# A change to a kernel

A Trainium2 kernel in Tile for eight cores. Each change is traced through the code before it is run; then its result is given, and at the end why.

## The inputs

From the reference program:

~~~python
kernel_name = 'mk_conv_attn_hybrid_d2_conv_nchw256_7828d5'
~~~

The reference program's inputs, by name, type and shape, before any split over the cores:

~~~text
x: bfloat16 [8, 256, 32, 32]
L0_conv_w_qkv: bfloat16 [256, 1536]
L0_conv_b_qkv: bfloat16 [1536]
L0_conv_w_out: bfloat16 [512, 256]
L0_conv_b_out: bfloat16 [256]
L1_attn_W: bfloat16 [256, 256]
L1_ffn_router_w: bfloat16 [8, 256]
L1_ffn_w1: bfloat16 [8, 256, 256]
L1_ffn_b1: bfloat16 [8, 256]
L1_ffn_w2: bfloat16 [8, 256, 256]
L1_ffn_b2: bfloat16 [8, 256]
~~~

## The kernel

This version passes the check below. Parts that the changes do not touch are left out, as marked.

~~~python
import concourse.bass as bass
import concourse.tile as tile
from concourse import mybir
from concourse.libnrt import PhysicalAddress, get_dma_mask_from_physical, logical_to_physical_core_id
F32 = mybir.dt.float32
BF16 = mybir.dt.bfloat16
ACTF = mybir.ActivationFunctionType
ALU = mybir.AluOpType
AX = mybir.AxisListType
GROUPS = [list(range(8))]
def input_shard_spec():
    return {"x": (("core_a", "core_b", "hbm"), None, None, None)}
def make_ident(nc, t):
    nc.gpsimd.memset(t, 0.0)
    nc.gpsimd.affine_select(
        out=t, in_=t, compare_op=ALU.not_equal, fill=1.0, base=0,
        pattern=[[-1, 128]], channel_multiplier=1,
    )
def kernel(tc, ins, outs):
# ... lines 20 to 28 left out
    with tc.tile_pool(name="const", bufs=1) as cp, \
         tc.tile_pool(name="ps", bufs=1, space=bass.MemoryType.PSUM) as pp:
        def big(n, dt=F32):
            return pp.tile([128, 4096 // (4 if dt == F32 else 2)], dt, name=n, tag="big", bufs=3)
        def mm(n, dt=F32):
            return pp.tile([128, 2048 // (4 if dt == F32 else 2)], dt, name=n, tag="mm", bufs=2)
        xT = cp.tile([128, 2, 1024], BF16, name="xT")
        wq = cp.tile([128, 2, 1536], BF16, name="wq")
        bq_st = cp.tile([128, 2, 64], BF16, name="bq_st")
        wz = cp.tile([128, 512], BF16, name="wz")
# ... lines 39 to 50 left out
        ident = cp.tile([128, 128], BF16, name="ident")
        make_ident(nc, ident[:])
        bv = cp.tile([128, 8, 64], BF16, name="bv")
        nc.gpsimd.dma_start(out=bv[:], in_=b_qkv.rearrange("(h t d) -> h t d", h=8, t=3)[:, 2, :].partition_broadcast(128))
        bo = cp.tile([128, 256], BF16, name="bo")
        nc.gpsimd.dma_start(out=bo[:], in_=b_out[:].partition_broadcast(128))
        wo = cp.tile([128, 8, 256], BF16, name="wo")
# ... lines 58 to 60 left out
        Wt = cp.tile([128, 2, 256], BF16, name="Wt")
        nc.sync.dma_start(out=Wt[:], in_=W.rearrange("(k p) d -> p k d", p=128))
        rb_st = cp.tile([128, 2, 256], BF16, name="rb_st")
# ... lines 64 to 66 left out
        b2t = cp.tile([128, 256], BF16, name="b2t")
        nc.gpsimd.memset(b2t[:], 0.0)
        nc.sync.dma_start(out=b2t[0:8, :], in_=b2[:])
        w1t = cp.tile([128, 8, 2, 256], BF16, name="w1t")
        w2t = cp.tile([128, 8, 2, 256], BF16, name="w2t")
        for e0 in range(0, 8, 2):
            nc.sync.dma_start(out=w1t[:, e0:e0 + 2], in_=w1[e0:e0 + 2].rearrange("e (k p) f -> p e k f", p=128))
            nc.sync.dma_start(out=w2t[:, e0:e0 + 2], in_=w2[e0:e0 + 2].rearrange("e (k p) f -> p e k f", p=128))
        neghalf = cp.tile([128, 8], F32, name="neghalf")
        nc.gpsimd.memset(neghalf[:], -0.5)
        rev = cp.tile([128, 4, 8], F32, name="rev")
        for e in range(8):
            nc.gpsimd.memset(rev[:, :, e:e + 1], float(8 - e))
        bqT = cp.tile([128, 24], F32, name="bqT")
        bq8 = cp.tile([128, 1], F32, name="bq8")
        rbT = cp.tile([128, 2, 2, 8], BF16, name="rbT")
        b1T = cp.tile([128, 2, 8], F32, name="b1T")
        ones = cp.tile([128, 128], F32, name="ones")
        nc.gpsimd.memset(ones[:], 1.0)
        half = cp.tile([128, 1], F32, name="half")
        nc.gpsimd.memset(half[:], 0.5)
        ibo = cp.tile([128, 128], BF16, name="ibo")
        nc.gpsimd.memset(ibo[:], 1.0 / 128)
# ... lines 90 to 100 stand in the diff
        k_sb = cp.tile([128, 8, 1024], BF16, name="k_sb")
        v_sb = cp.tile([128, 8, 512], BF16, name="v_sb")
        resT = cp.tile([128, 8, 512], BF16, name="resT")
        Z = cp.tile([128, 9, 8], F32, name="Z")
        shift = cp.tile([128, 1], F32, name="shift")
        sched = tc.manual_schedule(engines={PE, ACT, DVE, POOL})
        sched.__enter__()
        def proj_q(h, on_act=False):
            ps = mm("psq")
            for kc in range(2):
                for hf in range(2):
                    nc.tensor.matmul(ps[hf * 64:hf * 64 + 64, :], lhsT=wq5[:, kc, h, 0, :],
                                     rhs=xT[:, kc, hf * 512:hf * 512 + 512], start=kc == 0, stop=kc == 1)
            if on_act:
                nc.scalar.activation(out=q_sb[:, h, :], in_=ps[:], func=ACTF.Identity, bias=bq8[:], scale=0.125)
            else:
                nc.vector.tensor_scalar(out=q_sb[:, h, :], in0=ps[:], scalar1=bqT[:, 3 * h:3 * h + 1], scalar2=0.125, op0=ALU.add, op1=ALU.mult)
        def proj_k(h, hf):
            ps = mm("psk")
            for kc in range(2):
                for dup in range(2):
                    nc.tensor.matmul(ps[dup * 64:dup * 64 + 64, :], lhsT=wq5[:, kc, h, 1, :],
                                     rhs=xT[:, kc, hf * 512:hf * 512 + 512], start=kc == 0, stop=kc == 1)
            nc.vector.tensor_scalar(out=k_sb[:, h, hf * 512:hf * 512 + 512], in0=ps[:], scalar1=bqT[:, 3 * h + 1:3 * h + 2], scalar2=None, op0=ALU.add)
        def proj_v(jt):
            ps = mm("psv")
            for kc in range(2):
                nc.tensor.matmul(ps[:], lhsT=xT[:, kc, jt * 128:jt * 128 + 128], rhs=wq5[:, kc, :, 2, :], start=kc == 0, stop=kc == 1)
            nc.vector.tensor_tensor(out=v_sb[:, jt, :], in0=ps[:], in1=bv[:].rearrange("p h d -> p (h d)"), op=ALU.add)
        osum = {}
        def obank(c):
            t = osum[c // 2]
            o = (c % 2) * 256
            return (t[:, o:o + 256], t[:, 512 + o:512 + o + 256])
        def opre_a(p):
            t = osum[p] = big("osum")
            for hf in range(2):
                nc.tensor.matmul(t[:, hf * 512:hf * 512 + 512], lhsT=ibo[:], rhs=bo[:].unsqueeze(1).to_broadcast([128, 2, 256]), start=True, stop=False, skip_group_check=True)
        def opre_b(p):
            for c in (2 * p, 2 * p + 1):
                for hf in range(2):
                    nt = hf * 4 + c
                    for kc in range(2):
                        nc.tensor.matmul(obank(c)[hf][:, kc * 128:kc * 128 + 128], lhsT=xT[:, kc, nt * 128:nt * 128 + 128], rhs=ident[:], start=False, stop=False, skip_group_check=True)
        def oheads(p, hs):
            for c in (2 * p, 2 * p + 1):
                for h in hs:
                    for hf in range(2):
                        nc.tensor.matmul(obank(c)[hf], lhsT=resT[hf * 64:hf * 64 + 64, h, c * 128:c * 128 + 128], rhs=wo[hf * 64:hf * 64 + 64, h, :],
                                         start=False, stop=h == H - 1, skip_group_check=True)
        with tc.tile_pool(name="P", bufs=2) as Pp, tc.tile_pool(name="sm", bufs=2) as sp:
            wps = mm("warm")
            for i in range(10):
                nc.tensor.matmul(wps[:], lhsT=wz[:, 0:128], rhs=wz[:], start=True, stop=True)
            tp = mm("tp", BF16)
            nc.tensor.transpose(tp[:, 0:128], bq_st[:].rearrange("p a d -> p (a d)"), ident[:])
            nc.vector.tensor_copy(bqT[:], tp[:, 0:24])
            nc.vector.tensor_scalar(out=bq8[:], in0=bqT[:, 0:1], scalar1=0.125, scalar2=None, op0=ALU.mult)
            Ps, pvs, sct = {}, {}, {}
            zjunk = sp.tile([128, 512], BF16, name="zjunk", bufs=1)
            by_dve = lambda h, jt: 1 <= h <= 6 and jt in (1, 2, 3, 4)
            def qk(s):
# ... lines 163 to 165 left out
                ps = sct[s] = big("pss")
                for hf in range(2):
                    nc.tensor.matmul(ps[:, hf * 512:hf * 512 + 512], lhsT=k_sb[hf * 64:hf * 64 + 64, h, jt * 128:jt * 128 + 128],
                                     rhs=q_sb[hf * 64:hf * 64 + 64, h, :], start=True, stop=True)
# ... lines 170 to 173 left out
            def zsum(s):
                h, jt = divmod(s, 8)
                if by_dve(h, jt):
                    nc.vector.tensor_tensor_reduce(out=zjunk[:], in0=Ps[h][:, jt, 0:512], in1=Ps[h][:, jt, 512:1024], scale=1.0, scalar=0.0,
                                                   op0=ALU.add, op1=ALU.add, accum_out=Z[:, h, jt:jt + 1])
            def pv_scale(h):
                rz = sp.tile([128, 8], F32, name="rz")
                nc.vector.reciprocal(rz[:], Z[:, h, :])
                vs = sp.tile([128, 8, 64], BF16, name="vs")
                nc.vector.tensor_tensor(out=vs[:], in0=v_sb[:, :, h * 64:h * 64 + 64], in1=rz[:].unsqueeze(2).to_broadcast([128, 8, 64]), op=ALU.mult)
                pvs[h] = [vs, None]
            def pv_mm(h, jt, src=None):
                vs = pvs[h][0]
                if jt == 0:
                    pvs[h][1] = mm("pspv")
                acc = pvs[h][1]
                P = src if src is not None else Ps[h]
                for hf in range(2):
                    nc.tensor.matmul(acc[hf * 64:hf * 64 + 64, :], lhsT=vs[:, jt, :], rhs=P[:, jt, hf * 512:hf * 512 + 512],
# ... lines 193 to 197 left out
            def pv_few(h, j0, j1):
                if j0 == 0:
                    pvs[h] = [sp.tile([128, 8, 64], BF16, name="vs"), None]
                vs, n = pvs[h][0], j1 - j0
                rz = sp.tile([128, 8], F32, name="rz")
                nc.vector.reciprocal(rz[:, 0:n], Z[:, h, j0:j1])
                nc.vector.tensor_tensor(out=vs[:, j0:j1], in0=v_sb[:, j0:j1, h * 64:h * 64 + 64], in1=rz[:, 0:n].unsqueeze(2).to_broadcast([128, n, 64]), op=ALU.mult)
# ... lines 205 to 207 left out
            def l1_shift(step):
                if step == 0:
                    sq = sp.tile([128, 512], F32, name="sq", bufs=1)
# ... lines 211 to 213 left out
                if step == 1:
                    ssq = shf["ssq"] = sp.tile([128, 1], F32, name="ssq")
                    nc.vector.tensor_reduce(out=ssq[:], in_=shf["sq"][:], axis=AX.X, op=ALU.add)
                if step == 2:
                    ps = mm("pssq")
                    nc.tensor.matmul(ps[:, 0:1], lhsT=ones[:], rhs=shf["ssq"][:], start=True, stop=True)
                    tot = sp.tile([128, 1], F32, name="tot")
                    nc.vector.tensor_copy(tot[:], ps[:, 0:1])
                    root = sp.tile([128, 1], F32, name="root")
                    nc.gpsimd.tensor_tensor(out=root[:], in0=tot[:], in1=half[:], op=ALU.pow)
                    nc.gpsimd.tensor_scalar(out=shift[:], in0=root[:], scalar1=-3.2, scalar2=0.0, op0=ALU.mult, op1=ALU.add)
            def stage_small():
                tp = mm("tps", BF16)
                for i in range(2):
                    for k in range(2):
                        j = i * 2 + k
                        nc.tensor.transpose(tp[:, j * 128:j * 128 + 128], rb_st[:, i, k * 128:k * 128 + 128], ident[:])
                tpv = tp[:, 0:512].rearrange("p (i k e) -> p i k e", i=2, k=2)
# ... lines 232 to 295 left out
                        pv_few(7, 4, 5)
                    if jt == 7:
                        pv_few(7, 5, 6)
                        oheads(0, [6])
                        pv_few(7, 6, 7)
                        pv_few(7, 7, 8)
                        pv_out(7, parts=2)
                        opre_a(1)
                        oheads(0, [7])
                        opre_b(1)
                        oheads(1, range(8))
        lp = tc.alloc_tile_pool(name="late", bufs=1, reuse_waits="tile")
        t1 = lp.tile([128, 8, 256], F32, name="t1")
        t2 = t1
        xn = lp.tile([128, 8, 258], BF16, name="xn")
# ... lines 311 to 317 stand in the diff
        rs1 = lp.tile([128, 8], F32, name="rs1")
        nm1 = lp.tile([128, 8], F32, name="nm1")
        st2 = lp.tile([128, 8, 2], F32, name="st2")
        rs2 = lp.tile([128, 8], F32, name="rs2")
        nm2 = lp.tile([128, 8], F32, name="nm2")
        RZ = lp.tile([128, 8], F32, name="RZ")
# ... lines 324 to 332 stand in the diff
                ve = sp.tile([128, 2], F32, name="ve")
                nc.vector.tensor_scalar(out=ve[:], in0=st[:, sl, 1], scalar1=eps, scalar2=None, op0=ALU.add)
                nc.gpsimd.tensor_tensor(out=rs[:, sl], in0=ve[:], in1=neghalf[:, 0:2], op=ALU.pow)
            def negmean(st, rs, nm, sl):
                nc.vector.scalar_tensor_tensor(out=nm[:, sl], in0=st[:, sl, 0], scalar=-1.0, in1=rs[:, sl], op0=ALU.mult, op1=ALU.mult)
            def norm_a(dst, src, nm, rs, nt):
                nc.scalar.activation(out=dst, in_=src, func=ACTF.Identity, bias=nm[:, nt:nt + 1], scale=rs[:, nt:nt + 1])
            def norm_v(dst, src, st, rs, nt):
                nc.vector.tensor_scalar(out=dst, in0=src, scalar1=st[:, nt, 0:1], scalar2=rs[:, nt:nt + 1], op0=ALU.subtract, op1=ALU.mult)
            def pos(nt):
                return (nt % 4) * 2 + nt // 4
            def nat(j):
                return (j % 2) * 4 + j // 2
            def stats2(srcs, st, nts):
                b6 = [sp.tile([128, 6], F32, name="b6") for _ in srcs]
                for t, src in zip(b6, srcs):
                    nc.vector.bn_stats(t[:], src)
                for t, nt in zip(b6, nts):
                    nc.vector.bn_aggr(st[:, nt, :], t[:])
            def mid(fast):
                cs = lambda c: slice(c, 8, 4)
                tps, zps = {}, {}
                zps[0] = big("zpa")
                def warm(t, n):
# ... lines 357 to 367 stand in the diff
                    for hf in range(2):
                        for k in range(2):
                            nc.tensor.transpose(tps[c][:, (k * 2 + hf) * 128:(k * 2 + hf) * 128 + 128], xn[:, hf * 4 + c, k * 128:k * 128 + 128], ident[:])
                def xevac(c):
                    nc.vector.tensor_copy(xnT[:, :, c * 256:c * 256 + 256], tps[c][:, 0:512].rearrange("p (k n) -> p k n", k=2))
                def zproj(c):
                    zp = zps[c // 2][:, (c % 2) * 512:(c % 2) * 512 + 512]
                    for d in range(2):
                        for k in range(2):
                            nc.tensor.matmul(zp[:, d * 256:d * 256 + 256], lhsT=Wt[:, k, d * 128:d * 128 + 128], rhs=xnT[:, k, c * 256:c * 256 + 256], start=k == 0 and d == 0, stop=k == 1 and d == 1, skip_group_check=True)
                def zevac(c, act):
                    zp = zps[c // 2][:, (c % 2) * 512:(c % 2) * 512 + 512]
                    o, i = zT[:, :, c * 256:c * 256 + 256], zp.rearrange("p (d n) -> p d n", d=2)
                    if act:
# ... lines 382 to 427 stand in the diff
                for i in range(2):
                    j = 2 * mp + i
                    for k in range(2):
                        nc.tensor.matmul(S[:, i * 512:i * 512 + 512], lhsT=zT[:, k, j * 128:j * 128 + 128], rhs=xnT[:, k, h * 512:h * 512 + 512], start=k == 0, stop=k == 1)
            def s_exp(mp, h):
                nc.scalar.activation(out=PT[:, 2 * mp:2 * mp + 2, h * 512:h * 512 + 512], in_=ss[mp, h][:].rearrange("p (i n) -> p i n", i=2), func=ACTF.Exp, bias=shift[:])
# ... lines 434 to 458 stand in the diff
                if fast:
                    s_all(1, 1)
                y_mm(0, [3])
                if fast:
                    s_all(2, 1)
                    s_all(3, 1)
            def y_out(n0):
                for nt in (n0, n0 + 1):
                    nc.vector.reciprocal(RZ[:, nt:nt + 1], ys[nt][:, 256:257])
                    nc.vector.scalar_tensor_tensor(out=t2[:, nt, :], in0=ys[nt][:, 0:256], scalar=RZ[:, nt:nt + 1], in1=t1[:, nt, :], op0=ALU.mult, op1=ALU.add)
            def y_stats(n0):
                nts = (n0, n0 + 1)
# ... lines 471 to 484 stand in the diff
                        nc.tensor.transpose(tp[:, (k * 2 + i) * 128:(k * 2 + i) * 128 + 128], xbs[GT[g][i0 + i]][:, k * 128:k * 128 + 128], ident[:])
                o, s = xn2T[g][:, :, i0 * 128:i0 * 128 + 256], tp[:, 0:512].rearrange("p (k n) -> p k n", k=2)
                if act:
                    nc.scalar.copy(out=o, in_=s)
                else:
                    nc.vector.tensor_copy(o, s)
            B3 = [128, 4, 8]
            def bc(t):
                return t.unsqueeze(2).to_broadcast(B3)
            rt = {}
            def router_a(g):
                ps = big("psl")
                for i in range(4):
                    for k in range(2):
                        nc.tensor.matmul(ps[:, i * 8:i * 8 + 8], lhsT=xn2T[g][:, k, i * 128:i * 128 + 128], rhs=rbT[:, 0, k, :], start=(i == 0 and k == 0), stop=(i == 3 and k == 1), skip_group_check=True)
                psv = ps[:, 0:32].rearrange("p (t e) -> p t e", t=4)
                m4 = sp.tile([128, 4], F32, name="m4")
                d = sp.tile(B3, F32, name="d")
                nc.vector.tensor_reduce(out=m4[:], in_=psv, axis=AX.X, op=ALU.max)
                nc.vector.tensor_tensor(out=d[:], in0=psv, in1=bc(m4[:]), op=ALU.subtract)
                rt[g] = d
            def router_b(g):
                d = rt[g]
                th = sp.tile(B3, F32, name="th")
                nc.scalar.activation(out=th[:], in_=d[:], func=ACTF.Tanh, scale=0.5)
                key = sp.tile(B3, F32, name="key")
                nc.vector.scalar_tensor_tensor(out=key[:], in0=rev[:], scalar=2e-6, in1=d[:], op0=ALU.mult, op1=ALU.add)
                v8 = sp.tile(B3, F32, name="v8")
                for i in range(4):
                    nc.vector.max(out=v8[:, i, :], in_=key[:, i, :])
                den = sp.tile(B3, F32, name="den")
                nc.vector.tensor_scalar(out=den[:], in0=th[:], scalar1=-1.0, scalar2=1.0, op0=ALU.mult, op1=ALU.add)
                sel = sp.tile(B3, F32, name="sel")
                nc.vector.tensor_tensor(out=sel[:], in0=key[:], in1=v8[:, :, 1:2].to_broadcast(B3), op=ALU.is_ge)
                nc.vector.reciprocal(den[:], den[:])
                E = sp.tile(B3, F32, name="E")
                nc.vector.scalar_tensor_tensor(out=E[:], in0=th[:], scalar=1.0, in1=den[:], op0=ALU.add, op1=ALU.mult)
                s4 = sp.tile([128, 4], F32, name="s4")
                nc.vector.tensor_tensor(out=sel[:], in0=sel[:], in1=E[:], op=ALU.mult)
                nc.vector.tensor_reduce(out=s4[:], in_=E[:], axis=AX.X, op=ALU.add)
                dn = sp.tile([128, 4], F32, name="dn")
                nc.vector.tensor_reduce(out=dn[:], in_=sel[:], axis=AX.X, op=ALU.add)
                nc.vector.scalar_tensor_tensor(out=dn[:], in0=s4[:], scalar=1e-12, in1=dn[:], op0=ALU.mult, op1=ALU.max)
# ... lines 528 to 534 stand in the diff
            def router_d(g):
# ... lines 536 to 544 stand in the diff
                    for k in range(2):
                        nc.tensor.matmul(hp[:, f * 512:f * 512 + 512], lhsT=w1t[:, e, k, f * 128:f * 128 + 128], rhs=xn2T[g][:, k, :], start=k == 0, stop=k == 1)
                for f in range(2):
                    nc.scalar.activation(out=gelu_t(g, e)[:, f, :], in_=hp[:, f * 512:f * 512 + 512], func=ACTF.Gelu, bias=b1T[:, f, e:e + 1])
# ... lines 549 to 565 stand in the diff
                    y_stats(n0)
                for n0 in (0, 4):
# ... lines 568 to 595 stand in the diff
                nc.vector.tensor_reduce(out=f4[:, 1:2], in_=zf, axis=AX.X, op=ALU.min)
                nc.vector.tensor_scalar(out=f4[:, 4:5], in0=f4[:, 0:1], scalar1=1e33, scalar2=None, op0=ALU.is_gt)
                nc.vector.scalar_tensor_tensor(out=f4[:, 5:6], in0=f4[:, 1:2], scalar=1e-26, in1=f4[:, 4:5], op0=ALU.is_lt, op1=ALU.max)
            def check_b():
                nc.vector.tensor_reduce(out=f4[:, 2:3], in_=RZ[:], axis=AX.X, op=ALU.max)
                nc.vector.tensor_reduce(out=f4[:, 3:4], in_=RZ[:], axis=AX.X, op=ALU.min)
                nc.vector.scalar_tensor_tensor(out=f4[:, 6:7], in0=f4[:, 2:3], scalar=1e26, in1=f4[:, 5:6], op0=ALU.is_gt, op1=ALU.max)
                nc.vector.scalar_tensor_tensor(out=f4[:, 7:8], in0=f4[:, 3:4], scalar=1e-33, in1=f4[:, 6:7], op0=ALU.is_lt, op1=ALU.max)
            def check_c():
                ps = mm("psf")
                nc.tensor.matmul(ps[0:1, 0:1], lhsT=f4[:, 7:8], rhs=ones[:, 0:1], start=True, stop=True)
                nc.vector.tensor_copy(flag[:], ps[0:1, 0:1])
            def l0_safe():
                for h in range(H):
                    nmx = sp.tile([128, 8], F32, name="nmx")
                    for jt in range(8):
                        S = big("S0")
                        for hf in range(2):
                            nc.tensor.matmul(S[:, hf * 512:hf * 512 + 512], lhsT=k_sb[hf * 64:hf * 64 + 64, h, jt * 128:jt * 128 + 128],
                                             rhs=q_sb[hf * 64:hf * 64 + 64, h, :], start=True, stop=True)
                        nc.vector.tensor_reduce(out=nmx[:, jt:jt + 1], in_=S[:], axis=AX.X, op=ALU.max, negate=True)
# ... lines 617 to 623 stand in the diff
                        pv_mm(h, jt, PT)
                    pv_out(h)
            def l1_safe():
                for j in range(8):
                    S = big("S1")
                    for hf in range(2):
                        for k in range(2):
# ... lines 631 to 649 stand in the diff
                    opre_b(p)
                    oheads(p, range(8))
                mid(False)
# ... lines 653 to 683 stand in the diff
                        me = arm.pa.phys
                        if rank == 0:
                            total = 0
                            for r in range(1, 8):
                                src = logical_to_physical_core_id(base + r, arm.node_id_4, trn_type="TRN2")
                                total += bin(get_dma_mask_from_physical(src, me)).count("1")
                            tcc.wait_entry_barrier(synchronizes=[every[i][:]])
                            tcc.wait_inc(tcc.sems[i], total, acquire=[every[i][:]])
                        else:
                            dst = logical_to_physical_core_id(base, arm.node_id_4, trn_type="TRN2")
                            pa = PhysicalAddress.from_phys(dst, node_id=arm.node_id_4)
                            tcc.remote_dma(
                                every[i][:, rank - 1], ob[i][:],
# ... lines 697 to 735 stand in the diff
~~~

## The check

Each version is built for the chip and then run in the instruction-level simulator with its race detector on. The run must end, and the outputs must be finite and agree with the reference within bounds. A version can fail by a data race, a semaphore race, a deadlock, NaN or inf, wrong values, a read of memory that it has not written, or a refusal by the build. The simulator fills memory that was never written with NaN and refuses most reads of bytes that still belong to an earlier tile. Tile gives a tile its slot at its first write; tiles of one tag take their slots in the order in which the code first writes them, while other ready work may be reordered; a deadlock over slots is found when the kernel is built.

## Change 1, to the kernel above

~~~diff
--- before.py
+++ after.py
@@ -90,11 +90,11 @@
         cw = [cp.tile([128, 4, 128], BF16, name=f"cw{g}") for g in range(2)]
         for g in range(2):
             nc.gpsimd.memset(cw[g][:], 0.0)
-        PIECES = [(0, 256, (0, 1)), (512, 256, (0, 1)), (256, 256, (0, 1)), (768, 256, (0,)), (768, 256, (1,))]
+        PIECES = [(0, (0, 1), 0), (0, (0, 1), 1), (1, (0, 1), 0), (1, (0,), 1), (1, (1,), 1)]
         GT = [(0, 1, 4, 5), (2, 3, 6, 7)]
         every = []
-        for i, (_, ln, ds) in enumerate(PIECES):
-            ev = cp.tile([128, 7, len(ds), ln], BF16, name=f"every{i}")
+        for i, (_, qs, _) in enumerate(PIECES):
+            ev = cp.tile([128, 7, len(qs), 256], BF16, name=f"every{i}")
             nc.gpsimd.memset(ev[:], 0.0)
             every.append(ev)
         q_sb = cp.tile([128, 8, 512], BF16, name="q_sb")
@@ -311,7 +311,7 @@
         nc.gpsimd.memset(xn[:, :, 256:258], 1.0)
         xnT = lp.tile([128, 2, 1024], BF16, name="xnT")
         zT = lp.tile([128, 2, 1024], BF16, name="zT")
-        PT = lp.tile([128, 8, 1024], BF16, name="PT", tag="PT")
+        PT = lp.tile([128, 8, 1024], BF16, name="PT")
         xn2T = [lp.tile([128, 2, 512], BF16, name=f"xn2T{g}") for g in range(2)]
         u = lp.tile([128, 8, 256], BF16, name="u")
         st1 = lp.tile([128, 8, 2], F32, name="st1")
@@ -324,9 +324,10 @@
         ge = [lp.tile([128, 2, 512], BF16, name=f"ge{e}") for e in range(8)]
         cbc = [lp.tile([128, 8, 512], BF16, name=f"cbc{g}") for g in range(2)]
         cT = [lp.tile([128, 512], BF16, name=f"cT{g}") for g in range(2)]
-        ob = [lp.tile([128, len(ds), ln], BF16, name=f"ob{i}") for i, (_, ln, ds) in enumerate(PIECES)]
+        ob = [lp.tile([128, len(qs), 256], BF16, name=f"ob{i}") for i, (_, qs, _) in enumerate(PIECES)]
+        ge1 = lp.tile([128, 8, 2, 512], BF16, name="ge1")
         flag = lp.tile([1, 1], mybir.dt.int32, name="flag")
-        with tc.tile_pool(name="wk", bufs=2) as wp, tc.tile_pool(name="sm1", bufs=4) as sp, \
+        with tc.tile_pool(name="sm1", bufs=3) as sp, \
              tc.tile_pool(name="dr", bufs=1, space=bass.MemoryType.DRAM) as dp:
             cd = [dp.tile([8, 512], BF16, name=f"cd{g}") for g in range(2)]
             def rstd(st, rs, sl, eps):
@@ -357,11 +358,14 @@
                     for i in range(n):
                         nc.tensor.matmul(t[:, 0:512], lhsT=wz[:, 0:128], rhs=wz[:], start=True, stop=True)
                 def st(c):
-                    stats2(obank(c), st1, (c, c + 4))
+                    stats2([t1[:, c, :], t1[:, c + 4, :]], st1, (c, c + 4))
                     rstd(st1, rs1, cs(c), 1e-5)
                 def xnorm(c):
-                    negmean(st1, rs1, nm1, cs(c))
-                    norm_a(xn[:, c, 0:256], t1[:, c, :], nm1, rs1, c)
+                    if c < 2:
+                        negmean(st1, rs1, nm1, cs(c))
+                        norm_a(xn[:, c, 0:256], t1[:, c, :], nm1, rs1, c)
+                    else:
+                        norm_v(xn[:, c, 0:256], t1[:, c, :], st1, rs1, c)
                     norm_v(xn[:, c + 4, 0:256], t1[:, c + 4, :], st1, rs1, c + 4)
                 def xtrans(c):
                     tps[c] = mm("tpa", BF16)
@@ -382,46 +386,47 @@
                         nc.scalar.copy(out=o, in_=i)
                     else:
                         nc.vector.tensor_copy(o, i)
-                def t1copy(p):
-                    for hf in range(2):
-                        n0 = hf * 4 + 2 * p
-                        nc.scalar.copy(out=t1[:, n0:n0 + 2, :], in_=osum[p][:, hf * 512:hf * 512 + 512].rearrange("p (a n) -> p a n", a=2))
-                warm(zps[0], 2)
+                def t1copy(c):
+                    nc.scalar.copy(out=t1[:, c:c + 5:4, :], in_=osum[c // 2][:].rearrange("p (h n) -> p h n", h=2)[:, :, (c % 2) * 256:(c % 2) * 256 + 256])
+                t1copy(0)
+                t1copy(1)
                 st(0)
                 st(1)
-                t1copy(0)
+                warm(zps[0], 2)
                 xnorm(0)
                 xtrans(0)
                 warm(zps[0], 1)
                 xnorm(1)
                 xevac(0)
                 xtrans(1)
+                t1copy(2)
                 st(2)
                 xevac(1)
                 zproj(0)
                 zevac(0, True)
                 zproj(1)
                 zevac(1, True)
+                t1copy(3)
                 st(3)
                 if fast:
-                    s_mm(0, 0)
-                    s_mm(1, 0)
-                t1copy(1)
-                if fast:
-                    s_exp(0, 0)
+                    s_all(0, 0)
+                    s_all(1, 0)
+                y_alloc_b(0)
                 xnorm(2)
                 xtrans(2)
+                if fast:
+                    y_mm(0, [0], (2, 4))
                 xevac(2)
-                if fast:
-                    s_exp(1, 0)
                 xnorm(3)
                 xtrans(3)
-                xevac(3)
                 zps[1] = big("zpb")
                 zproj(2)
                 zevac(2, False)
+                if fast:
+                    y_mm(0, [1], (2, 4))
+                xevac(3)
                 zproj(3)
-                zevac(3, True)
+                zevac(3, False)
             ys, ss = {}, {}
             def s_mm(mp, h):
                 S = ss[mp, h] = big("S")
@@ -434,25 +439,24 @@
             def s_all(mp, h):
                 s_mm(mp, h)
                 s_exp(mp, h)
-            def y_mm(h, mps):
+            def y_mm(h, mps, r=(0, 4)):
                 for mp in mps:
-                    for nt in GT[h]:
+                    for nt in GT[h][r[0]:r[1]]:
                         for j in (2 * mp, 2 * mp + 1):
                             nc.tensor.matmul(ys[nt], lhsT=PT[:, j, pos(nt) * 128:pos(nt) * 128 + 128], rhs=xn[:, nat(j), 0:257], start=j == 0, stop=j == 7)
-            def y_alloc(h):
+            def y_alloc_a(h):
                 for nt in GT[h][:2]:
                     ys[nt] = mm("psy")[:, 0:257]
+            def y_alloc_b(h):
                 t = big("psyb")
                 for i, nt in enumerate(GT[h][2:]):
                     ys[nt] = t[:, i * 512:i * 512 + 257]
             def l1_a(fast):
                 if fast:
                     s_all(2, 0)
-                y_alloc(0)
-                y_mm(0, [0])
-                if fast:
                     s_all(3, 0)
-                y_mm(0, [1])
+                y_alloc_a(0)
+                y_mm(0, [0, 1], (0, 2) if fast else (0, 4))
                 if fast:
                     s_all(0, 1)
                 y_mm(0, [2])
@@ -471,14 +475,14 @@
                 stats2([t2[:, nt, :] for nt in nts], st2, nts)
                 rstd(st2, rs2, slice(n0, n0 + 2), 1e-5)
             def resid(nt):
-                nc.gpsimd.tensor_tensor(out=u[:, nt, :], in0=t2[:, nt, :], in1=xbs[nt][:], op=ALU.add)
-            xbs = [lp.tile([128, 256], BF16, name=f"xb{nt}") for nt in range(8)]
+                nc.gpsimd.tensor_tensor(out=u[:, nt, :], in0=t2[:, nt, :], in1=xbs[nt], op=ALU.add)
+            xbs = [zT[:, nt // 4, (nt % 4) * 256:(nt % 4) * 256 + 256] for nt in range(8)]
             def norm2(nt, act):
                 xb = xbs[nt]
                 if act:
-                    norm_a(xb[:], t2[:, nt, :], nm2, rs2, nt)
+                    norm_a(xb, t2[:, nt, :], nm2, rs2, nt)
                 else:
-                    norm_v(xb[:], t2[:, nt, :], st2, rs2, nt)
+                    norm_v(xb, t2[:, nt, :], st2, rs2, nt)
             def trans2(g, i0, tp, act):
                 for i in range(2):
                     for k in range(2):
@@ -528,7 +532,7 @@
                 nc.vector.reciprocal(dn[:], dn[:])
                 nc.vector.tensor_tensor(out=cw[g][:, :, 0:8], in0=sel[:], in1=bc(dn[:]), op=ALU.mult)
             def router_c(g):
-                tp = mm("tpc", BF16)
+                tp = (mm if g else big)("tpc", BF16)
                 for i in range(4):
                     nc.tensor.transpose(tp[:, i * 128:i * 128 + 128], cw[g][:, i, :], ident[:])
                 nc.vector.tensor_copy(cT[g][:], tp[:, 0:512])
@@ -536,9 +540,9 @@
                 nc.sync.dma_start(out=cd[g][:], in_=cT[g][0:8, :])
                 for e in range(0, 8, 2):
                     nc.sync.dma_start(out=cbc[g][:, e:e + 2], in_=cd[g][e:e + 2, :].partition_broadcast(128))
-            ge1 = []
+            ya = {}
             def gelu_t(g, e):
-                return ge[e][:] if g == 0 else ge1[0][:, e]
+                return ge[e][:] if g == 0 else ge1[:, e]
             def up(g, e):
                 hp = big("hp")
                 for f in range(2):
@@ -549,17 +553,47 @@
             def scale(g, e):
                 t = gelu_t(g, e)
                 nc.vector.tensor_tensor(out=t, in0=t, in1=cbc[g][:, e, :].unsqueeze(1).to_broadcast([128, 2, 512]), op=ALU.mult)
-            def down(g, q, e, dst, first):
-                for d, ps in dst:
-                    for f in range(2):
-                        nc.tensor.matmul(ps, lhsT=w2t[:, e, f, d * 128:d * 128 + 128], rhs=gelu_t(g, e)[:, f, q * 256:q * 256 + 256],
-                                         start=(e == 0 and f == 0 and d == first), stop=False, skip_group_check=True)
-            def finish(g, q, dst):
-                for d, ps in dst:
-                    for i in range(2):
-                        nt = GT[g][q * 2 + i]
-                        nc.tensor.matmul(ps[:, i * 128:i * 128 + 128], lhsT=u[:, nt, d * 128:d * 128 + 128], rhs=ident[:], start=False, stop=False, skip_group_check=True)
-                    nc.tensor.matmul(ps, lhsT=b2t[:, d * 128:d * 128 + 128], rhs=cT[g][:, q * 256:q * 256 + 256], start=False, stop=True, skip_group_check=True)
+            def down(g, e, d, ps, cols, stop=False):
+                for f in range(2):
+                    nc.tensor.matmul(ps, lhsT=w2t[:, e, f, d * 128:d * 128 + 128], rhs=gelu_t(g, e)[:, f, cols],
+                                     start=False, stop=stop and f == 1, skip_group_check=True)
+            def base(g, d, ps, q0, n):
+                nc.tensor.matmul(ps, lhsT=b2t[:, d * 128:d * 128 + 128], rhs=cT[g][:, q0 * 256:q0 * 256 + n], start=True, stop=False, skip_group_check=True)
+                for i in range(n // 128):
+                    nc.tensor.matmul(ps[:, i * 128:i * 128 + 128], lhsT=u[:, GT[g][q0 * 2 + i], d * 128:d * 128 + 128], rhs=ident[:], start=False, stop=False, skip_group_check=True)
+            ALLC = slice(0, 512)
+            def moe_a():
+                for e in range(6, 8):
+                    up(0, e)
+                tpb = [mm("tpb", BF16) for _ in range(2)]
+                for nt in (2, 3, 6, 7):
+                    norm2(nt, False)
+                trans2(1, 0, tpb[0], False)
+                trans2(1, 2, tpb[1], False)
+                for nt in GT[0]:
+                    resid(nt)
+                for e in range(2):
+                    scale(0, e)
+                router_a(1)
+                router_b(1)
+                for e in range(2, 8):
+                    scale(0, e)
+                for nt in GT[1]:
+                    resid(nt)
+                ya[0] = mm("ya")
+                base(0, 0, ya[0][:], 0, 512)
+                for e in range(8):
+                    down(0, e, 0, ya[0][:], ALLC, e == 7)
+                    up(1, e)
+                    if e == 3:
+                        router_c(1)
+                        router_d(1)
+                for e in range(8):
+                    scale(1, e)
+                ya[1] = mm("ya")
+                base(0, 1, ya[1][:], 0, 512)
+                for e in range(8):
+                    down(0, e, 1, ya[1][:], ALLC, e == 7)
             def tail(main):
                 for n0 in (0, 4):
                     y_out(n0)
@@ -568,28 +602,30 @@
                     negmean(st2, rs2, nm2, slice(n0, n0 + 1))
                     norm2(n0, True)
                     norm2(n0 + 1, False)
-                y_alloc(1)
+                y_alloc_a(1)
+                y_alloc_b(1)
                 y_mm(1, range(3))
                 tpa, tpb = big("tpa", BF16), big("tpb", BF16)
                 trans2(0, 0, tpa, True)
                 trans2(0, 2, tpb, False)
                 y_mm(1, [3])
                 router_a(0)
+                y_out(6)
                 router_b(0)
+                up(0, 0)
+                up(0, 1)
+                router_c(0)
+                router_d(0)
                 y_out(2)
-                y_out(6)
-                up(0, 0)
                 if main:
                     check_b()
                     check_c()
-                up(0, 1)
-                router_c(0)
-                if main:
-                    rvs.append(nc.values_load(flag[0:1, 0:1], min_val=0, max_val=128))
+                y_stats(6)
                 y_stats(2)
-                y_stats(6)
-                for e in range(2, 6):
-                    up(0, e)
+                up(0, 2)
+                up(0, 3)
+                up(0, 4)
+                up(0, 5)
             def check_a():
                 zf = Z[:, 0:8].rearrange("p a b -> p (a b)")
                 nc.vector.tensor_reduce(out=f4[:, 0:1], in_=zf, axis=AX.X, op=ALU.max)
@@ -617,7 +653,7 @@
                         nc.scalar.activation(out=PT[:, jt, :], in_=S[:], func=ACTF.Exp, bias=nmx[:, jt:jt + 1], accum_out=Z[:, h, jt:jt + 1])
                     rz = sp.tile([128, 8], F32, name="rzs")
                     nc.vector.reciprocal(rz[:], Z[:, h, :])
-                    vs = wp.tile([128, 8, 64], BF16, name="vss", bufs=1)
+                    vs = u[:, 0:2, :].rearrange("p a (b d) -> p (a b) d", d=64)
                     nc.vector.tensor_tensor(out=vs[:], in0=v_sb[:, :, h * 64:h * 64 + 64], in1=rz[:].unsqueeze(2).to_broadcast([128, 8, 64]), op=ALU.mult)
                     pvs[h] = [vs, None]
                     for jt in range(8):
@@ -631,19 +667,20 @@
                             nc.tensor.matmul(S[:, hf * 512:hf * 512 + 512], lhsT=xnT[:, k, j * 128:j * 128 + 128], rhs=zT[:, k, hf * 512:hf * 512 + 512], start=k == 0, stop=k == 1)
                     nmx = sp.tile([128, 1], F32, name="nmx1")
                     nc.vector.tensor_reduce(out=nmx[:], in_=S[:], axis=AX.X, op=ALU.max, negate=True)
-                    Pn = wp.tile([128, 1024], BF16, name="Pn", bufs=1)
+                    Pn = u[:, 4:8, :].rearrange("p a n -> p (a n)")
                     nc.scalar.activation(out=Pn[:], in_=S[:], func=ACTF.Exp, bias=nmx[:])
                     tp = mm("tpp", BF16)
                     for m in range(8):
                         nc.tensor.transpose(tp[:, m * 128:m * 128 + 128], Pn[:, m * 128:m * 128 + 128], ident[:])
                     nc.vector.tensor_copy(PT[:, :, j * 128:j * 128 + 128], tp[:].rearrange("p (m n) -> p m n", m=8))
             f4 = lp.tile([128, 8], F32, name="f4")
-            rvs = []
             mid(True)
             check_a()
             l1_a(True)
             tail(True)
-            with tc.If(rvs[0] != 0, preferred_fallthrough_block=True):
+            moe_a()
+            rv = nc.values_load(flag[0:1, 0:1], min_val=0, max_val=128)
+            with tc.If(rv != 0, preferred_fallthrough_block=True):
                 l0_safe()
                 for p in range(2):
                     opre_a(p)
@@ -653,31 +690,12 @@
                 l1_safe()
                 l1_a(False)
                 tail(False)
-            router_d(0)
-            for nt in (2, 3, 6, 7):
-                norm2(nt, False)
-            for nt in GT[0]:
-                resid(nt)
-            up(0, 6)
-            tpb = mm("tpb", BF16)
-            trans2(1, 0, tpb, False)
-            up(0, 7)
-            tpb = mm("tpb", BF16)
-            trans2(1, 2, tpb, False)
-            router_a(1)
-            for e in range(2):
-                scale(0, e)
-            router_b(1)
-            for nt in GT[1]:
-                resid(nt)
-            for e in range(2, 8):
-                scale(0, e)
+                moe_a()
             sched.__exit__(None, None, None)
-            ge1.append(lp.tile([128, 8, 2, 512], BF16, name="ge1", tag="PT"))
             ov = out.rearrange("b (d p) h w -> p b d (h w)", p=128)
             with tc.collective(replica_groups=GROUPS, shared_outs=[ev[:] for ev in every], sems=len(PIECES)) as tcc:
                 def send(i):
-                    n0, ln, ds = PIECES[i]
+                    g, qs, d = PIECES[i]
                     for arm in tc.SwitchCoreId([mybir.EngineType.Pool]):
                         rank = arm.logical % 8
                         base = arm.logical - rank
@@ -697,39 +715,27 @@
                                 remote_sem=tcc.sems[i], pid=pa.pnc, routing_id=pa.rid,
                                 dma_engine_mask=get_dma_mask_from_physical(me, dst),
                             )
-                    for j, d in enumerate(ds):
-                        eng = nc.sync if d == 0 else nc.scalar
-                        eng.dma_start(out=ov[:, 0, d, n0:n0 + ln], in_=ob[i][:, j, :])
-                        eng.dma_start(out=ov[:, 1:8, d, n0:n0 + ln], in_=every[i][:, :, j, :])
+                    for j, q in enumerate(qs):
+                        n0 = g * 256 + q * 512
+                        eng = nc.sync if j == 0 else nc.scalar
+                        eng.dma_start(out=ov[:, 0, d, n0:n0 + 256], in_=ob[i][:, j, :])
+                        eng.dma_start(out=ov[:, 1:8, d, n0:n0 + 256], in_=every[i][:, :, j, :])
                 with tc.manual_schedule(engines={PE, ACT, DVE}):
-                    def piece(i, dsts, g, q):
-                        finish(g, q, dsts)
-                        for j, (d, ps) in enumerate(dsts):
-                            nc.scalar.copy(out=ob[i][:, j, :], in_=ps)
+                    def piece(i, ps):
+                        nc.scalar.copy(out=ob[i][:].rearrange("p q n -> p (q n)"), in_=ps)
                         send(i)
-                    def both(t):
-                        return [(0, t[:, 0:256]), (1, t[:, 256:512])]
-                    ya = both(mm("ya"))
+                    piece(0, ya[0][:])
+                    piece(1, ya[1][:])
+                    yc = mm("yc")
+                    base(1, 0, yc[:], 0, 512)
+                    yd = big("yd")
+                    for q in range(2):
+                        base(1, 1, yd[:, q * 512:q * 512 + 256], q, 256)
                     for e in range(8):
-                        down(0, 0, e, ya, 0)
-                        up(1, e)
-                        if e == 3:
-                            router_c(1)
-                            router_d(1)
-                    piece(0, ya, 0, 0)
-                    for e in range(8):
-                        scale(1, e)
-                    ya = both(mm("ya"))
-                    for e in range(8):
-                        down(0, 1, e, ya, 0)
-                    piece(1, ya, 0, 1)
-                    ya = both(mm("ya"))
-                    for e in range(8):
-                        down(1, 0, e, ya, 0)
-                    piece(2, ya, 1, 0)
-                    for d in range(2):
-                        ya = [(d, mm("yc")[:, 0:256])]
+                        down(1, e, 0, yc[:], ALLC, e == 7)
+                    piece(2, yc[:])
+                    for q in range(2):
                         for e in range(8):
-                            down(1, 1, e, ya, d)
-                        piece(3 + d, ya, 1, 1)
+                            down(1, e, 1, yd[:, q * 512:q * 512 + 256], slice(q * 256, q * 256 + 256), e == 7)
+                        piece(3 + q, yd[:, q * 512:q * 512 + 256])
         lp.release()
~~~

### Trace

1. Hunks in order.
 - `PIECES` becomes (g, qs, d) and `every` is reshaped.
 - PT loses its shared tag.
 - `ob` is reshaped, `ge1` becomes its own late tile, pool `wk` goes, and `sm1` has 3 buffers.
 - `mid` copies osum to t1 per chunk, takes statistics from t1, and starts `y_mm` early into `psyb` (tag big).
 - `y_alloc` splits into a (tag mm) and b (tag big).
 - `xbs` become views of zT.
 - `router_c(0)` moves to tag big.
 - `down`/`finish` become `down`/`base`. New `moe_a` holds the group 0 output in `ya[0]`, `ya[1]` (tag mm).
 - `tail` is reordered.
 - `vss` and `Pn` become views of u.
 - `moe_a` runs before the If and again inside it, and `values_load` follows the first run.
 - The collective's pieces read `ya`, `yc` and `yd`.

2. Do the pieces still cover the output? Each old `every` pair is 7*2*256*2 = 7168 B and each single 3584 B, 28672 B in all; the new shapes give the same. Piece 0 has g=0, d=0, with n0 = 0 and 512. GT[0] = (0,1,4,5), so columns 0:256 are tokens 0..255 and 256:512 are tokens 512..767. This agrees. Pieces 3 and 4 have g=1, d=1, n0 = 256 and 768, one q each. Five pieces, five semaphores.

3. `t1copy(c)`: for c=0, `t1[:, 0:5:4, :]` is rows 0 and 4; for c=3, `3:8:4` is rows 3 and 7. The source is [128,2,512] sliced to [128,2,256], halves hf=0 and hf=1, as `obank(c)` lays them out. ScalarE may read PSUM. `stats2` reads t1 after the copy of the same rows. For c=2,3 nm1 is unwritten, but `norm_v` takes st1 and rs1 only.

4. Tag big (3 slots) through `mid(True)`: osum0, osum1, zpa are live. S(0,0) takes osum0's slot after `t1copy(1)`. S(1,0) and psyb take those freed by `t1copy(3)` and `zevac(1)`. zpb takes one freed by `s_exp(0,0)`, which is traced before it and waits only on earlier work. psyb is first written by `y_mm(0, [0], (2, 4))`, before zpb. DVE's `zevac(2)` waits for `zproj(2)`, and `zproj(3)` for the later `xevac(3)`. No cycle appears.

5. Early `y_mm` operands: nt=4,5 with j=0,1 read PT columns 128:256 and 384:512 from `s_exp(0,0)`, and xn rows nat(0)=0 and nat(1)=4 from `xnorm(0)`. With mps [1], nat gives 1 and 5. The two outputs lie in different banks of psyb. In the slow arm `y_mm(0, [0, 1], ... (0, 4))` starts all four. Each group starts at j==0 and stops at j==7.

6. `xbs` over zT: the last fast reads of zT are S(2,1) and S(3,1) in `l1_a`, traced before `norm2` in `tail`, so Tile records the WAR edge. In the slow arm `zevac` rewrites zT and `norm2` then rewrites every view.

7. `tail`: psy for nt 2,3 holds both mm slots until `y_out(2)`, hence `router_c(0)` in big. `check_c` takes mm after `y_out(2)`. RZ is complete by `check_b`: rows 0,1,4,5, then 6,7, then 2,3. The three big slots turn over as `y_out(6)` and the gelus finish.

8. Space, in bytes. Const tiles printed: 109568. Late tiles: 100736 (t1 8192, xn 4128, xnT 4096, zT 4096, PT 16384, xn2T 4096, u 4096, small 288, ge 16384, cbc 16384, cT 2048, ob 4096, ge1 16384, flag and f4 64). `sm1`: seven tags of 128 and eight of 32, 1152 by 3 = 3456. The sum is 213760, against about 208 KiB = 212992 in the Trainium skill's SBUF page. That figure is approximate and some const lines are left out, so a refusal is possible and stays unproven.

9. `moe_a`, arithmetic. `base(0, 0, ya[0][:], 0, 512)` opens the bank with `start=True`, adds u transposed for GT[0][0..3] at columns 0,128,256,384, and `down` for e=0..7 adds without start, stopping at e=7, f=1. One bank holds 512 fp32. cT rows 8 and up are zero, because cw was zeroed. The values are right where they land.

10. Who owns what `piece(0, ya[0][:])` reads? The first `moe_a()` executes `ya[0] = mm("ya")`, then `ya[1] = mm("ya")`; call these tiles M0 and M1. Under `with tc.If(rv != 0, ...)` the second `moe_a()` executes the same lines at trace time whether or not the branch is taken on the chip. The Python dict now holds new tiles N0 and N1. The code after the If reads `ya[0]`, that is N0, whose only writers are instructions inside the If.

11. Is the branch taken on ordinary inputs? It needs flag nonzero, built from `is_gt` 1e33, 1e26 and `is_lt` 1e-26, 1e-33 tests; it is the overflow fallback with `preferred_fallthrough_block=True`. Checked inputs that agree with the reference through the main path leave flag at 0, so the If is skipped and N0, N1 are never written.

12. Could N0 simply be the same bytes as M0, with everything well? M0 and M1 have no reader after their `down` matmuls, so they are released there. M1 may even be given M0's slot: when M1 is first written, M0's last access is already behind it on PE. Inside the If tag mm passes through `tpa`, `psy`, `tpb` and more before N0. Nothing ties N0 to M0. Even where the addresses match, the bytes belong to tile M0 or M1, not N0, and the simulator refuses most reads of bytes still belonging to an earlier tile, this ACT copy's among them.

13. Do other results cross the If the same way? t1, u, xn2T, ge, ge1, cT, cbc, zT, cw and RZ are each allocated once outside, so both arms write the same tile. `rt`, `ys`, `ss` and `tps` are not read after the If. `ya` alone crosses it under two allocations.

14. Remaining places. `vs` as u[:, 0:2] viewed [128,8,64] is contiguous and 1024 B; `Pn` as u[:, 4:8] is 2048 B. u is rebuilt by `resid` in the inner `moe_a`. `yd` uses separate banks for q=0 and q=1, each with its own `start=True`. `yc` takes an mm slot after a `piece` copy frees one; no cycle.

15. Weighing. The arithmetic, indices and slot turnover hold. The fault followed through is `piece(0, ya[0][:])` and `piece(1, ya[1][:])`, reading tiles written only in a branch that is skipped, on every schedule. The space total is a possible earlier refusal, within the uncertainty of the limit. The forecast is that the simulator should stop at the ACT copy out of `ya`, on bytes this tile never wrote and an earlier tile still owns.

Verdict before the run: it reads memory that it has not written, or goes out of bounds (chance of passing: 14 in 100).

### Result

The version deadlocked.

~~~text
concourse.bass_interp.DeadlockException: Deadlock detected!
Tile ge1_1003 (needed by I-1497, InstActivation from kernel.py::552) is waiting for a slot of tag 'ge1' (without tag= or offset=, a tile's tag is its name) of pool 'late' (bufs=1); all of that tag's slots are held by ge1_987.
Tile hp_1519 (needed by I-1520, InstMatmult from kernel.py::550) is waiting for a slot of tag 'big' of pool 'ps' (bufs=3); all of that tag's slots are held by hp_1492, hp_1501, hp_1510.
If the tiles on a line above must be live at the same time, raise bufs= for their tag or give some of them another tag.
Core 0, ins I-1498, InstActivation from kernel.py::552 deadlocked waiting for instruction I-1497, InstActivation from kernel.py::552 to start in instruction I-1498
Core 0, ins I-1506, InstActivation from kernel.py::552 deadlocked waiting for instruction I-1498, InstActivation from kernel.py::552 to start in instruction I-1506
Core 0, ins I-1521, InstMatmult from kernel.py::550 deadlocked waiting for instruction I-1520, InstMatmult from kernel.py::550 to start in instruction I-1521
Core 0, ins I-1522, InstMatmult from kernel.py::550 deadlocked waiting for instruction I-1521, InstMatmult from kernel.py::550 to start in instruction I-1522
Core 0, ins I-1524, InstActivation from kernel.py::552 deadlocked waiting for instruction I-1521, 
~~~

## Trying a fix

The message puts ge1_1003 behind tag 'ge1', bufs=1, held by ge1_987. The comprehension `name=f"ge{e}"` already names its second tile ge1; the change's new `name="ge1"` joins that tag. `up(1, 0)` writes the new tile while `ge[1]` still has later reads, such as `down(0, 1, 1, ...)`. ACT stops, so hp_1492, hp_1501 and hp_1510 fill 'big' and hp_1519 waits; the listing is cut after that. The repair needs separate storage. A rename would add 2048 B, to step 8's 213760; PT is the same size, is dead by `moe_a` and is rewritten in the slow arm, so a view serves. Steps 10 to 13 also hold: `ya` crosses the If under two allocations. Copying into `ob` inside `moe_a` lets both arms write one tile; holding both mm slots across the If would starve the arm.

~~~diff
--- before.py
+++ after.py
@@ -326,5 +326,5 @@
         cT = [lp.tile([128, 512], BF16, name=f"cT{g}") for g in range(2)]
         ob = [lp.tile([128, len(qs), 256], BF16, name=f"ob{i}") for i, (_, qs, _) in enumerate(PIECES)]
-        ge1 = lp.tile([128, 8, 2, 512], BF16, name="ge1")
+        ge1 = PT[:].rearrange("p e (f n) -> p e f n", f=2)
         flag = lp.tile([1, 1], mybir.dt.int32, name="flag")
         with tc.tile_pool(name="sm1", bufs=3) as sp, \
@@ -591,8 +591,10 @@
                 for e in range(8):
                     scale(1, e)
+                nc.scalar.copy(out=ob[0][:].rearrange("p q n -> p (q n)"), in_=ya[0][:])
                 ya[1] = mm("ya")
                 base(0, 1, ya[1][:], 0, 512)
                 for e in range(8):
                     down(0, e, 1, ya[1][:], ALLC, e == 7)
+                nc.scalar.copy(out=ob[1][:].rearrange("p q n -> p (q n)"), in_=ya[1][:])
             def tail(main):
                 for n0 in (0, 4):
@@ -725,6 +727,6 @@
                         nc.scalar.copy(out=ob[i][:].rearrange("p q n -> p (q n)"), in_=ps)
                         send(i)
-                    piece(0, ya[0][:])
-                    piece(1, ya[1][:])
+                    send(0)
+                    send(1)
                     yc = mm("yc")
                     base(1, 0, yc[:], 0, 512)
~~~

The group 1 gelus no longer wait for a slot: their writes wait only for the `y_mm` reads of PT, which stand earlier on PE. `ob[0]` and `ob[1]` are one allocation each, filled in the main path and again in the arm, so the sends read written bytes. Late space falls to 84352 B and the printed total to 197376. The remaining risk is a slot cycle or race that the first deadlock hid, in the arm or the collective. Chance of passing: 77 in 100.

The patched version passed the check.

The run confirms that the deadlock is gone; it was not made on a chip. The patch cures the fault, but gives up `ge1` as a tile of its own. No run tested the `ob` copies alone. The forecast's "wait only for the `y_mm` reads of PT" is false: each group 1 Gelu also waits for its `up` matmuls, and in the arm for the safe path's uses of PT.

## Why change 1 failed

Without `tag=` or `offset=`, a tile's tag is its name, as the message prints, and pool `late` gives each tag one slot. Before the change, `name="ge1", tag="PT"` kept the two names apart. The wait cannot end: the d=1 loop that last reads `ge[1]` in `moe_a` stands on PE behind the `up(1, e)` matmuls, and those need the Gelus that are stopped.

On a chip. The build stops while the instructions are being ordered, so no program exists and nothing reaches a chip.

The trace in hindsight. Step 1 went wrong with "`ge1` becomes its own late tile" in so far as that means storage of its own: the tile shares the slot of `ge[1]`. Step 8 built on it. Step 1 noted that PT loses its shared tag, but no step asked which tag `ge1` falls back to once its own `tag="PT"` is gone. Step 8 also counts `ge` and `ge1` apart: sharing a slot, they need 30720 bytes, not 32768, so its sum should be 211712, below the 212992 it quoted.

No step ran the `up(1, e)` loop of `moe_a` by hand. Step 7 follows the `big` slots through `tail` only, and the Gelus of `up(1, e)`, which write `ge1`, went unexamined. Step 15's claim that "slot turnover" holds is therefore false, and its forecast of a stop at the ACT copy out of `ya` did not come true.

The finding of steps 10 to 12, `ya[0]` and `ya[1]` read after the If from tiles allocated in the arm, was not run, because the build stopped first. The patched version does not have it: both copies into `ob` sit inside `moe_a`, and `send(0)` and `send(1)` replace the reads.

To carry over. When a change drops an explicit `tag=` or adds a tile to a pool, work out the tag of every tile in that pool, with f-string names expanded, and compare each with the new tile's tag. If tags match, trace whether more of those tiles than `bufs=` must be live at once; with `bufs=1`, that is whether the first tile's last use cannot come before the second's first write.
